# A change to a kernel

A Trainium2 kernel in raw Bass. Each change is traced through the code before it is run; then its result is given, and at the end why.

## The inputs

From the reference program:

~~~python
kernel_name = 'mk_gnn_preln_d2_gnn_r8_2d8234'
_drawn_inputs = setup_inputs
def setup_inputs(seed: int=0):
    np.random.seed(seed)
    _w = jnp.asarray
    def _rec_inputs():
        import jax
        import jax.numpy as jnp
        _gk = jax.random.key(seed)
        x = -8.776e-05 + 1 * jax.random.normal(jax.random.fold_in(_gk, 1), (6250, 512), jnp.float32)
        src = jax.random.randint(jax.random.fold_in(_gk, 2), (100000,), 0, 6250, jnp.int32)
        dst = jnp.minimum((6250 * jax.random.uniform(jax.random.fold_in(_gk, 3), (100000,)) ** 2.0).astype(jnp.int32), 49999)
        _o = jnp.argsort(dst, stable=True)
        src = src[_o]
        dst = dst[_o]
        return (x, src, dst)
    x, src, dst = _rec_inputs()
    def _L0_gnn_setup():
        import jax, jax.numpy as jnp
        import numpy as np
        N_NODES = 1250
        N_EDGES = 20000
        D_IN = 512
        D_OUT = 512
        key = jax.random.key(seed)
        k1, k2, k3 = jax.random.split(key, 3)
        x = jax.random.normal(k1, (N_NODES, D_IN), dtype=jnp.float32)
        W = jax.random.normal(k2, (D_IN, D_OUT), dtype=jnp.float32) * (1.0 / np.sqrt(D_IN))
        b = jnp.zeros((D_OUT,), dtype=jnp.float32)
        edge_index = jax.random.randint(k3, (2, N_EDGES), 0, N_NODES, dtype=jnp.int32)
        return {'x': x, 'W': W, 'b': b, 'edge_index': edge_index}
    _L0_gnn_all = _L0_gnn_setup()
    _L0_gnn_in = {k: v for k, v in _L0_gnn_all.items() if k in ('W', 'b')}
    del _L0_gnn_all
    def _L1_gnn_setup():
        import jax, jax.numpy as jnp
        import numpy as np
        LN_EPS = 1e-05
        key = jax.random.key(seed)
        k1, k2, k3, k4 = jax.random.split(key, 4)
        N, D, E = (1250, 512, 18750)
        scale = 1.0 / np.sqrt(D)
        return {'node_feature': jax.random.normal(k1, (N, D), dtype=jnp.float32), 'edge_index': jax.random.randint(k2, (2, E), 0, N, dtype=jnp.int64), 'ln_gamma': jnp.ones((D,), dtype=jnp.float32), 'ln_beta': jnp.zeros((D,), dtype=jnp.float32), 'w_l': jax.random.normal(k3, (D, D), dtype=jnp.float32) * scale, 'b_l': jnp.zeros((D,), dtype=jnp.float32), 'w_r': jax.random.normal(k4, (D, D), dtype=jnp.float32) * scale}
    _L1_gnn_all = _L1_gnn_setup()
    _L1_gnn_in = {k: v for k, v in _L1_gnn_all.items() if k in ('ln_gamma', 'ln_beta', 'w_l', 'b_l', 'w_r')}
    del _L1_gnn_all
    return {'x': x, 'src': src, 'dst': dst, 'L0_gnn_W': _L0_gnn_in['W'], 'L0_gnn_b': _L0_gnn_in['b'], 'L1_gnn_ln_gamma': _L1_gnn_in['ln_gamma'], 'L1_gnn_ln_beta': _L1_gnn_in['ln_beta'], 'L1_gnn_w_l': _L1_gnn_in['w_l'], 'L1_gnn_b_l': _L1_gnn_in['b_l'], 'L1_gnn_w_r': _L1_gnn_in['w_r']}
def setup_inputs(seed=0):
    import zlib
    import numpy as np
    out = dict(_drawn_inputs(seed))
    spreads = {'L0_gnn_b': (0.0, 0.1),
     'L1_gnn_ln_gamma': (1.0, 0.2),
     'L1_gnn_ln_beta': (0.0, 0.1),
     'L1_gnn_b_l': (0.0, 0.1)}
    factors = {}
    for name, (base, spread) in spreads.items():
        noise = np.random.default_rng([zlib.crc32(name.encode()), seed]).standard_normal(out[name].shape)
        drawn = base * np.exp(spread * noise) if base else spread * noise
        out[name] = jnp.asarray(drawn.astype(out[name].dtype))
    for name, factor in factors.items():
        out[name] = (out[name] * factor).astype(out[name].dtype)
    return out
~~~

## The kernel

This version passes the check below. Parts that the changes do not touch are left out, as marked.

~~~python
from contextlib import ExitStack
import concourse.bass as bass
from concourse import mybir
ALU = mybir.AluOpType
ACT = mybir.ActivationFunctionType
F32 = mybir.dt.float32
F16 = mybir.dt.float16
I32 = mybir.dt.int32
U32 = mybir.dt.uint32
P = 128
QUAD = 4
RING = 16
RQ = RING // QUAD
SQ = 8
EPS = 1e-5
UP = 2048.0
HIST_COLS = 40
X_GROUP = 7
def ds(start, size):
    return bass.ds(start, size)
def gnn_kernel(nc, x, src, dst, W0, b0, gamma, beta, w_l, b_l, w_r, out):
    N, D = x.shape
    E = src.shape[0]
    KC = D // P
    NT = (N + P - 1) // P
    LAST = N - (NT - 1) * P
    NB = (E + P - 1) // P
    FULLB = E // P
    BC = (NB + P - 1) // P
    NQ = (NB + QUAD - 1) // QUAD
    STEPS = NQ + NT - 1
    GROUPS = (NB + RING - 1) // RING
    HP = 125
    HC = E // HP
    CHUNKS = HC // HIST_COLS
    XG = NT // X_GROUP
    DIG = NT + P
    assert HP * HC == E and CHUNKS * HIST_COLS == HC and XG * X_GROUP == NT and D == 512
    table = [nc.dram_tensor(f"table{n}", [NT * P, 2 * D], F16, kind="Internal").ap() for n in range(2)]
    xT_dram = nc.dram_tensor("xT_dram", [NT * P, D], F32, kind="Internal").ap()
    with ExitStack() as ctx:
        def sb(name, shape, dt):
            return ctx.enter_context(nc.sbuf_tensor(name, shape, dt))
        def bank(name):
            return ctx.enter_context(nc.psum_tensor(name, [P, 512], F32))
        def sem(name):
            return ctx.enter_context(nc.semaphore(name))
        nodes = sb("nodes", [P, NT * D], F32)
        nodes16 = nodes[:, :].bitcast(F16)
        ring = sb("ring", [P, RING * 2 * D], F16)
        sel = sb("sel", [P, SQ * QUAD * P], F16)
        weights = sb("weights", [P, 3 * KC * D], F32)
        w0_sb, wl_sb, wr_sb = (weights[:, n * KC * D:(n + 1) * KC * D] for n in range(3))
        b0_sb = sb("b0_sb", [P, D], F32)
        Bl = sb("Bl", [P, D], F32)
        Br = sb("Br", [P, D], F32)
        work = sb("work", [P, 13 * D], F32)
        def wk(n):
            return work[:, n * D:(n + 1) * D]
        agg = work[:, 0:2 * D]
        aggT, act_sum, x1, g1, zs = wk(2), wk(3), wk(4), wk(5), wk(6)
        zT = work[:, 7 * D:9 * D]
        beta_b = act_sum
        stage = work[:, 9 * D:11 * D].bitcast(F16)
        res = work[:, 9 * D:11 * D]
        xin = work[:, 11 * D:13 * D]
        t32 = work[:, 0:2 * D]
        dstT = sb("dstT", [P, NQ * QUAD], F32)
        srcT = sb("srcT", [P, NQ * QUAD], U32)
        idx = sb("idx", [P, 2 * RING], U32)
        iotaf = sb("iotaf", [P, P], F32)
        tile0 = sb("tile0", [P, NT], F32)
        thr = sb("thr", [P, 1], F32)
        ident = sb("ident", [P, P], F32)
# ... lines 75 to 78 left out
        eps = sb("eps", [P, 1], F32)
        one_c = sb("one_c", [P, 1], F32)
        gcol = sb("gcol", [P, KC], F32)
        bcol = sb("bcol", [P, KC], F32)
        mv0 = sb("mv0", [P, NT, 2], F32)
        cnt = sb("cnt", [P, NT], F32)
        cols = sb("cols", [P, 10, NT], F32)
        deg, sdeg, dinv, sdx, rstd0, scale0, bias0, dinv_up, cinv_up, has = (cols[:, n, :] for n in range(10))
        be_c = sb("be_c", [P, 1], F32)
        be_i = sb("be_i", [1, NT + 1], I32)
        st = sb("st", [P, 12], F32)
        mv = sb("mv", [P, 4], F32)
        rs = sb("rs", [P, 12], F32)
        natd = sel[:, 0:2 * BC * P].bitcast(I32)
        nats = sel[:, 2 * BC * P:4 * BC * P].bitcast(I32)
        natf = weights[:, 0:2 * BC * P]
# ... lines 95 to 97 left out
        iotax = weights[:, KC * D:KC * D + DIG * HIST_COLS // 2].bitcast(F16)
        onehot = ring[:, :]
        OH = DIG * HIST_COLS
        stats0 = ring[:, 2 * OH:2 * OH + 12 * NT].bitcast(F32).rearrange("p (t s) -> p t s", s=6)
        hcnt = work[0:NT, 12 * D:12 * D + P]
        onesf = work[:, 12 * D + P:12 * D + 2 * P]
        last_lane = work[:, 12 * D + 2 * P:12 * D + 3 * P]
        wnat = work[:, 4 * HC:4 * HC + 4 * D]
        aggp = ctx.enter_context(nc.psum_tensor("aggp", [P, 2 * 512], F32))
        trp, outp, ztp, misc, misc2 = (bank(n) for n in ("trp", "outp", "ztp", "misc", "misc2"))
        outs = (outp, misc)
        ld_d125, ld_nat, ld_w, ld_small = (sem(n) for n in ("ld_d125", "ld_nat", "ld_w", "ld_small"))
        ld_x = [sem(f"ld_x{g}") for g in range(XG)]
        consts, natz, nat_cast, nat_tr, nat_cp = (sem(n) for n in ("consts", "natz", "nat_cast", "nat_tr", "nat_cp"))
        digits, oh_made, oh_used, hist = (sem(n) for n in ("digits", "oh_made", "oh_used", "hist"))
        dchain, cnt_ok, deg_ok, sdeg_ok, var_ok, sdx_ok, scale_ok = (
            sem(n) for n in ("dchain", "cnt_ok", "deg_ok", "sdeg_ok", "var_ok", "sdx_ok", "scale_ok"))
        bcast, be_ok, be_row, meta = (sem(n) for n in ("bcast", "be_ok", "be_row", "meta"))
        t_made, split0, t1_stored = (sem(n) for n in ("t_made", "split0", "t1_stored"))
        wl_ld, w_tr, w_cp, beta_made, bias_mm, w_done = (
            sem(n) for n in ("wl_ld", "w_tr", "w_cp", "beta_made", "bias_mm", "w_done"))
        got = [[sem(f"got{l}_{j}") for j in range(RING)] for l in range(2)]
        def two(name):
            return [sem(f"{name}{l}") for l in range(2)]
# ... lines 122 to 129 left out
        passed, passed_v = sem("passed"), sem("passed_v")
        vchain = sem("vchain")
        block = ctx.enter_context(nc.Block())
        @block.sync
        def _(sp):
            sp.dma_start(d125[0:HP, :], dst.rearrange("(p c) -> p c", p=HP)).then_inc(ld_d125, 16)
            sp.wait_ge(natz, 2)
            whole = (BC - 1) * P
            for nat, e in ((natd, dst), (nats, src)):
                sp.dma_start(nat[:, 0:whole].rearrange("p (c l) -> p c l", l=P),
                             e[0:whole * P].rearrange("(c p l) -> p c l", p=P, l=P)).then_inc(ld_nat, 16)
                sp.dma_start(nat[0:FULLB - whole, whole:whole + P],
                             e[whole * P:FULLB * P].rearrange("(p l) -> p l", l=P)).then_inc(ld_nat, 16)
                sp.dma_start(nat[FULLB - whole:NB - whole, whole:whole + E - FULLB * P],
                             e[FULLB * P:E].rearrange("(p l) -> p l", p=1)).then_inc(ld_nat, 16)
            sp.dma_start(b0_sb[:, :], b0.rearrange("(a d) -> a d", a=1).broadcast_to((P, D))).then_inc(ld_small, 16)
            sp.dma_start(Br[:, :], b_l.rearrange("(a d) -> a d", a=1).broadcast_to((P, D))).then_inc(ld_small, 16)
            with nc.allow_non_contiguous_dma("512 numbers, once"):
                sp.dma_start(gcol[:, :], gamma.rearrange("(c p) -> p c", p=P)).then_inc(ld_small, 16)
                sp.dma_start(bcol[:, :], beta.rearrange("(c p) -> p c", p=P)).then_inc(ld_small, 16)
            for g in range(XG):
                t0 = g * X_GROUP
                n = X_GROUP if g < XG - 1 else X_GROUP - 1
                sp.dma_start(nodes[:, t0 * D:(t0 + n) * D].rearrange("p (t d) -> p t d", d=D),
                             x[t0 * P:(t0 + n) * P, :].rearrange("(t p) d -> p t d", p=P)).then_inc(ld_x[g], 16)
                if g == XG - 1:
                    sp.wait_ge(consts, 1)
                    sp.dma_start(nodes[0:LAST, (NT - 1) * D:NT * D], x[(NT - 1) * P:N, :]).then_inc(ld_x[g], 16)
            sp.wait_ge(hist, 1)
            sp.dma_start(w0_sb[:, :].rearrange("p (c n) -> p c n", n=D),
                         W0.rearrange("(c p) n -> p c n", p=P)).then_inc(ld_w, 16)
            for n, w in enumerate((w_l, w_r)):
                if n == 1:
                    sp.wait_ge(w_tr, KC)
                sp.dma_start(wnat.rearrange("p (c n) -> p c n", n=D),
                             w.rearrange("(c p) n -> p c n", p=P)).then_inc(wl_ld, 16)
            for g in range(XG):
                sp.wait_ge(split0, X_GROUP * (g + 1))
                t0 = g * X_GROUP
                sp.dma_start(table[0][t0 * P:(t0 + X_GROUP) * P, :].rearrange("(t p) c -> p t c", p=P),
                             nodes16[:, t0 * 2 * D:(t0 + X_GROUP) * 2 * D].rearrange("p (t c) -> p t c", c=2 * D)
                             ).then_inc(t1_stored, 16)
            for l in range(2):
                with sp.Fori(0, GROUPS) as g:
                    for j in range(RING):
                        sp.wait_ge(got[l][j], g * 16 + 16)
                        if j % QUAD == QUAD - 1:
                            sp.sem_inc(arrived[l], 1)
        @block.gpsimd
        def _(pool):
            pool.memset(natd, -1).then_inc(natz, 1)
            pool.memset(nats, 0).then_inc(natz, 1)
            pool.iota(iotax[:, 0:NT * HIST_COLS], [[1, NT], [0, HIST_COLS]], base=0, channel_multiplier=0,
                      allow_small_or_imprecise_dtypes=True).then_inc(digits, 1)
            pool.iota(iotax[:, NT * HIST_COLS:], [[1, P], [0, HIST_COLS]], base=0, channel_multiplier=0,
                      allow_small_or_imprecise_dtypes=True).then_inc(digits, 1)
            pool.memset(nodes[:, (NT - 1) * D:NT * D], 0.0).then_inc(consts, 1)
            for t, v in ((ident, 0.0), (ident16, 0.0), (zero16, 0.0), (onesf, 1.0), (last_lane, 1.0), (eps, EPS), (one_c, 1.0)):
                pool.memset(t[:, :], v).then_inc(consts, 1)
            pool.iota(iotaf[:, :], [[1, P]], base=0, channel_multiplier=0,
                      allow_small_or_imprecise_dtypes=True).then_inc(consts, 1)
            pool.iota(tile0[:, :], [[P, NT]], base=0, channel_multiplier=0,
                      allow_small_or_imprecise_dtypes=True).then_inc(consts, 1)
            pool.iota(thr[:, :], [[0, 1]], base=P, channel_multiplier=P,
                      allow_small_or_imprecise_dtypes=True).then_inc(consts, 1)
            pool.wait_ge(consts, 11)
            for m in (ident, ident16):
                pool.affine_select(out=m[:, :], in_=m[:, :], compare_op=ALU.not_equal, fill=1.0,
                                   base=0, pattern=[[-1, P]], channel_multiplier=1).then_inc(consts, 1)
            pool.affine_select(out=last_lane[:, :], in_=last_lane[:, :], compare_op=ALU.is_ge, fill=0.0,
                               base=-(P - 1), pattern=[[0, P]], channel_multiplier=1).then_inc(consts, 1)
            for l in range(2):
                if l == 0:
                    pool.wait_ge(t1_stored, 16 * XG)
                    pool.wait_ge(meta, 2)
                else:
                    pool.wait_ge(t2_stored, 16 * NT)
                    pool.wait_ge(arrived[0], NQ)
                    pool.wait_ge(s_free[0], STEPS + SQ)
                pool.sem_inc(freed[l], RQ)
                def gather_round(g, q):
                    for j in range(RING):
                        if j % QUAD == 0:
                            pool.wait_ge(freed[l], g * RQ + (j // QUAD + 1))
                            pool.sem_inc(passed, 1)
                        if j == 0:
                            pool.tensor_copy(idx[:, q * RING:(q + 1) * RING], srcT[:, ds(g * RING, RING)]).then_inc(idx_set[l], 1)
                            pool.wait_ge(idx_set[l], g + 1)
                            pool.sem_inc(passed, 1)
                        c = q * RING + j
                        pool.indirect_dma_start(
                            out=ring[:, j * 2 * D:(j + 1) * 2 * D], out_offset=None, in_=table[l],
                            in_offset=bass.IndirectOffsetOnAxis(ap=idx[:, c:c + 1], axis=0)).then_inc(got[l][j], 16)
                assert GROUPS % 2 == 1
                with pool.Fori(0, GROUPS - 1, 2) as g:
                    gather_round(g, 0)
                    gather_round(g + 1, 1)
                gather_round(GROUPS - 1, 0)
        def live(T, back, count=NT):
            return not isinstance(T, int) or 0 <= T - back < count
        def tiles(eng, body, first, drain):
            for T in range(first):
                body(T, T % 2)
# ... lines 233 to 237 left out
                body(T, T % 2)
        @block.scalar
        def _(act):
            act.wait_ge(consts, 14)
            for n, w in enumerate((wl_sb, wr_sb)):
                for c in range(KC):
                    act.wait_ge(w_tr, n * KC + c + 1)
                    if n == 0 and c == 0:
                        act.wait_ge(nat_tr, 2 * BC)
                    nc.scalar.activation(w[:, c * D:(c + 1) * D], ztp[:, :], ACT.Copy).then_inc(w_cp, 1)
            act.wait_ge(deg_ok, 1)
            nc.scalar.activation(sdeg, deg, ACT.Sqrt).then_inc(sdeg_ok, 1)
            act.wait_ge(var_ok, NT)
            nc.scalar.activation(sdx, mv0[:, :, 1], ACT.Sqrt, bias=eps[:, :]).then_inc(sdx_ok, 1)
            act.wait_ge(scale_ok, 1)
            def scaled(T, q):
                nc.scalar.activation(t32[:, q * D:(q + 1) * D], nodes[:, ds(T * D, D)], ACT.Relu,
                                     bias=bias0[:, ds(T, 1)], scale=scale0[:, ds(T, 1)]).then_inc(t_made, 1)
            scaled(0, 0)
            scaled(1, 1)
            with act.Fori(2, NT - 1, 2) as T:
                for q in range(2):
                    act.wait_ge(split0, T + q - 1)
                    scaled(T + q, q)
            act.wait_ge(split0, NT - 2)
            scaled(NT - 1, 0)
            def selection(l, T):
                lo = act.value_load(be_i[0:1, ds(T, 1)], min_val=0, max_val=NQ - 1)
                hi = act.value_load(be_i[0:1, ds(T + 1, 1)], min_val=0, max_val=NQ - 1)
                nc.scalar.activation(iota_t[:, :], iotaf[:, :], ACT.Identity, bias=tile0[:, ds(T, 1)]).then_inc(s_iota[l], 1)
                act.wait_ge(s_iota[l], T + 1)
                with act.Fori(lo, hi + 1) as qd:
                    act.wait_ge(s_free[l], qd + T + 1)
                    o = ((qd + T) & 1) * (QUAD * P)
                    for j in range(QUAD):
                        ins = nc.scalar.activation(absd[:, ds(o + j * P, P)], iota_t[:, :], ACT.Abs,
                                                   bias=dstT[:, ds(qd * QUAD + j, 1)], scale=-1.0)
                    ins.then_inc(s_abs[l], 1)
                    act.wait_ge(s_abs[l], qd + T + 1)
                    nc.scalar.activation(sel[:, ds(((qd + T) & (SQ - 1)) * (QUAD * P), QUAD * P)],
                                         absd[:, ds(o, QUAD * P)], ACT.Relu,
                                         bias=one_c[:, :], scale=-1.0).then_inc(s_ready[l], 1)
            def load_x(T, q):
                if live(T, 2):
                    act.wait_ge(tin_used[0], T - 1)
                if live(T, 1):
                    act.wait_ge(tin_ld[0], T * 16)
                rows = LAST if isinstance(T, int) and T == NT - 1 else P
                act.dma_start(xin[0:rows, q * D:(q + 1) * D], x[ds(T * P, rows), :]).then_inc(tin_ld[0], 16)
            def store_table(T, q):
                act.wait_ge(split_ok, T + 1)
                if live(T, 1):
                    act.wait_ge(t2_stored, T * 16)
                act.dma_start(table[1][ds(T * P, P), :], stage[:, q * 2 * D:(q + 1) * 2 * D]).then_inc(t2_stored, 16)
            def store_zT(T, q):
                act.wait_ge(zT_ok, T + 1)
                if live(T, 1):
                    act.wait_ge(zT_stored, T * 16)
                act.dma_start(xT_dram[ds(T * P, P), :], zT[:, q * D:(q + 1) * D]).then_inc(zT_stored, 16)
            def first_phase(T, q):
                if live(T, 3):
                    load_x(T - 3, 1 - q)
                if live(T, 5):
                    store_table(T - 5, 1 - q)
                if live(T, 6):
                    store_zT(T - 6, q)
                if live(T, 0):
                    selection(0, T)
# ... lines 306 to 310 left out
            def load_xT(T, q):
                if live(T, 2):
                    act.wait_ge(mm_done[1], T - 1)
                if live(T, 1):
                    act.wait_ge(tin_ld[1], T * 16)
                act.dma_start(xin[:, q * D:(q + 1) * D], xT_dram[ds(T * P, P), :]).then_inc(tin_ld[1], 16)
            def store_out(T, q):
                act.wait_ge(res_ok[1], T + 1)
                if live(T, 1):
                    act.wait_ge(out_stored, T * 16)
                rows = LAST if isinstance(T, int) and T == NT - 1 else P
                act.dma_start(out[ds(T * P, rows), :], res[0:rows, q * D:(q + 1) * D]).then_inc(out_stored, 16)
            def second_phase(T, q):
                if live(T, 2):
                    load_xT(T - 2, q)
                if live(T, 5):
                    store_out(T - 5, 1 - q)
                if live(T, 0):
                    selection(1, T)
# ... lines 330 to 335 left out
        def _(pe):
            pe.wait_ge(consts, 14)
            pe.wait_ge(nat_cast, 2)
            for k in range(2 * BC):
                bk = (misc, misc2)[k % 2]
                if k >= 2:
                    pe.wait_ge(nat_cp, k - 1)
                pe.transpose(bk[:, 0:P], natf[:, k * P:(k + 1) * P], ident[:, :]).then_inc(nat_tr, 1)
            pe.wait_ge(nat_cp, 2 * BC)
            ends = dstT[:, 0:NQ * QUAD].rearrange("p (q j) -> p q j", j=QUAD)[:, 0:NQ - 1, QUAD - 1]
            pe.matmul(outp[:, 0:NQ - 1], last_lane[:, :], ends, start=True, stop=True).then_inc(bcast, 1)
            pe.wait_ge(meta, 1)
            for k in range(CHUNKS):
                pe.wait_ge(oh_made, k + 1)
                o = (k % 2) * OH
                v = onehot[0:HP, o:o + OH].rearrange("p (v c) -> p v c", c=HIST_COLS)
                for c in range(HIST_COLS):
                    mm = pe.matmul(misc[0:NT, 0:P], v[:, 0:NT, c], v[:, NT:DIG, c],
                                   start=(k == 0 and c == 0), stop=(k == CHUNKS - 1 and c == HIST_COLS - 1))
                mm.then_inc(oh_used, 1)
            pe.wait_ge(hist, 1)
            pe.transpose(misc2[:, 0:NT], hcnt, ident[0:NT, 0:NT]).then_inc(cnt_ok, 1)
            pe.wait_ge(be_ok, 1)
            pe.matmul(misc[0:1, 0:NT], be_c[0:NT, :], ident[0:NT, 0:NT], start=True, stop=True,
                      skip_group_check=True).then_inc(be_row, 1)
            for n in range(2):
                pe.wait_ge(wl_ld, 16 * (n + 1))
                for c in range(KC):
                    if n or c:
                        pe.wait_ge(w_cp, n * KC + c)
                    for r in range(KC):
                        mm = pe.transpose(ztp[:, r * P:(r + 1) * P], wnat[:, r * D + c * P:r * D + (c + 1) * P], ident[:, :])
                    mm.then_inc(w_tr, 1)
            pe.wait_ge(beta_made, KC)
            pe.wait_ge(w_cp, 2 * KC)
            for w, bk in ((wl_sb, outp), (wr_sb, trp)):
                for c in range(KC):
                    mm = pe.matmul(bk[:, :], beta_b[:, c * P:(c + 1) * P], w[:, c * D:(c + 1) * D],
                                   start=(c == 0), stop=(c == KC - 1))
                mm.then_inc(bias_mm, 1)
            pe.wait_ge(ld_w, 16)
            pe.wait_ge(split0, NT)
            def gathered(l, T, q):
                a = aggp[:, q * 512:(q + 1) * 512]
                lo = pe.value_load(be_i[0:1, ds(T, 1)], min_val=0, max_val=NQ - 1)
                hi = pe.value_load(be_i[0:1, ds(T + 1, 1)], min_val=0, max_val=NQ - 1)
                if live(T, 2):
                    pe.wait_ge(agg_out[l], T - 1)
                def quad(qd, first):
                    pe.wait_ge(arrived[l], qd + 1)
                    pe.wait_ge(s_ready[l], qd + T + 1)
                    o = ((qd + T) & (SQ - 1)) * (QUAD * P)
                    r = (qd & (RQ - 1)) * (QUAD * 2 * D)
                    for j in range(QUAD):
                        s = sel[:, ds(o + j * P, P)]
                        mm = pe.matmul(a, s, ring[:, ds(r + j * 2 * D, D)], start=first and j == 0, stop=False,
                                       skip_group_check=True)
                        if not first and j == 0:
                            mm.then_inc(freed[l], 1)
                        mm = pe.matmul(a, s, ring[:, ds(r + j * 2 * D + D, D)], start=False, stop=False,
                                       skip_group_check=True)
                    mm.then_inc(s_free[l], 1)
                quad(lo, True)
                with pe.If(lo < hi):
                    with pe.Fori(lo + 1, hi + 1) as qd:
                        quad(qd, False)
                if l == 0:
                    pe.matmul(a, ident16[:, :], nodes16[:, ds(T * 2 * D, D)], start=False, stop=False, skip_group_check=True)
                    mm = pe.matmul(a, ident16[:, :], nodes16[:, ds(T * 2 * D + D, D)], start=False, stop=True,
                                   skip_group_check=True)
                else:
                    mm = pe.matmul(a, ident16[:, :], zero16[:, 0:1].broadcast_to((P, D)), start=False, stop=True, skip_group_check=True)
                mm.then_inc(agg_done[l], 1)
            def turn_agg(l, T, q):
                pe.wait_ge(agg_out[l], T + 1)
                if live(T, 1):
                    pe.wait_ge(aggT_ok[l], T)
                for c in range(KC):
                    mm = pe.transpose(trp[:, c * P:(c + 1) * P], agg[:, q * D + c * P:q * D + (c + 1) * P], ident[:, :])
                mm.then_inc(agg_tr[l], 1)
            def project(l, T, q, w, more=None):
                pe.wait_ge(aggT_ok[l], T + 1)
                if live(T, 2):
                    pe.wait_ge(mm_read[l], T - 1)
                out2 = outs[q]
                for c in range(KC):
                    mm = pe.matmul(out2[:, :], aggT[:, c * P:(c + 1) * P], w[:, c * D:(c + 1) * D],
                                   start=(c == 0), stop=(c == KC - 1 and more is None))
                if more is not None:
                    pe.wait_ge(tin_ld[l], T * 16 + 16)
                    for c in range(KC):
                        mm = pe.matmul(out2[:, :], xin[:, q * D + c * P:q * D + (c + 1) * P], more[:, c * D:(c + 1) * D],
                                       start=False, stop=(c == KC - 1))
                mm.then_inc(mm_done[l], 1)
            def turn_z(T):
                pe.wait_ge(split_ok, T + 1)
                if live(T, 1):
                    pe.wait_ge(zT_ok, T)
                for c in range(KC):
                    mm = pe.transpose(ztp[:, c * P:(c + 1) * P], zs[:, c * P:(c + 1) * P], ident[:, :])
                mm.then_inc(z_tr, 1)
            def first_phase(T, q):
                if live(T, 0):
                    gathered(0, T, q)
                if live(T, 4):
                    turn_z(T - 4)
                if live(T, 2):
                    project(0, T - 2, q, w0_sb)
                if live(T, 1):
                    turn_agg(0, T - 1, 1 - q)
# ... lines 446 to 453 left out
            pe.wait_ge(agg_out[0], NT)
            pe.wait_ge(w_done, 2 * KC)
            tiles(pe, second_phase, 6, 2)
        @block.vector
        def _(dve):
            v = nc.vector
            link_n = [0]
            def link(ins, sem_=dchain):
                link_n[0] += 1
                ins.then_inc(dchain, 1)
                dve.wait_ge(dchain, link_n[0])
            dve.wait_ge(ld_nat, 96)
            v.tensor_copy(natf[:, 0:BC * P], natd).then_inc(nat_cast, 1)
            v.tensor_copy(natf[:, BC * P:2 * BC * P], nats).then_inc(nat_cast, 1)
            for k in range(2 * BC):
                bk = (misc, misc2)[k % 2]
                dve.wait_ge(nat_tr, k + 1)
                to = dstT if k < BC else srcT
                b = (k % BC) * P
                n = min(P, NQ * QUAD - b)
                v.tensor_copy(to[:, b:b + n], bk[:, 0:n]).then_inc(nat_cp, 1)
            dve.wait_ge(nat_cp, 2 * BC)
            v.memset(be_i[0:1, 0:1], 0).then_inc(meta, 1)
            v.memset(be_c[:, :], 0.0).then_inc(meta, 1)
            dve.wait_ge(ld_d125, 16)
            v.tensor_scalar(dig_i[0:HP, 0:HC], d125[0:HP, :], 7, None, ALU.arith_shift_right).then_inc(digits, 1)
            v.tensor_scalar(dig_i[0:HP, HC:2 * HC], d125[0:HP, :], P - 1, None, ALU.bitwise_and).then_inc(digits, 1)
            dve.wait_ge(digits, 4)
            v.tensor_copy(dig[0:HP, :], dig_i[0:HP, :]).then_inc(digits, 1)
# ... lines 483 to 491 left out
                        iotax[0:HP, a * HIST_COLS:(a + n) * HIST_COLS].rearrange("p (v c) -> p v c", c=HIST_COLS),
                        ALU.is_equal)
                ins.then_inc(oh_made, 1)
            dve.wait_ge(oh_used, CHUNKS)
            v.tensor_copy(hcnt, misc[0:NT, 0:P]).then_inc(hist, 1)
            dve.wait_ge(bcast, 1)
            v.tensor_scalar(act_sum[:, 0:NQ - 1], outp[:, 0:NQ - 1], thr[:, :], 0.0, ALU.is_lt, ALU.add,
                            accum_out=be_c[:, 0:1]).then_inc(be_ok, 1)
            dve.wait_ge(be_ok, 1)
            dve.wait_ge(cnt_ok, 1)
            link(v.tensor_copy(cnt[:, :], misc2[:, 0:NT]))
            v.tensor_scalar(deg, cnt[:, :], 1.0, None, ALU.add).then_inc(deg_ok, 1)
            dve.wait_ge(be_row, 1)
            v.tensor_copy(be_i[0:1, 1:NT + 1], misc[0:1, 0:NT]).then_inc(be_row, 1)
            link(v.tensor_scalar(has, cnt[:, :], 1.0, None, ALU.min))
            link(v.tensor_scalar(cinv_up, cnt[:, :], 1.0, None, ALU.max))
            link(v.reciprocal(cinv_up, cinv_up))
            link(v.tensor_scalar(cinv_up, cinv_up, 1.0 / UP, None, ALU.mult))
            dve.wait_ge(ld_small, 64)
            for c in range(KC):
                v.tensor_scalar(beta_b[:, c * P:(c + 1) * P], onesf[:, :], bcol[:, c:c + 1], None,
                                ALU.mult).then_inc(beta_made, 1)
            for T in range(NT):
                if T % X_GROUP == 0:
                    g = T // X_GROUP
                    dve.wait_ge(ld_x[g], 32 if g == XG - 1 else 16)
                link(v.bn_stats(stats0[:, T, :], nodes[:, T * D:(T + 1) * D]))
                v.bn_aggr(mv0[:, T, :], stats0[:, T, :]).then_inc(var_ok, 1)
            dve.wait_ge(sdeg_ok, 1)
            link(v.reciprocal(dinv, sdeg))
            link(v.tensor_scalar(dinv_up, dinv, 1.0 / UP, None, ALU.mult))
            dve.wait_ge(sdx_ok, 1)
            link(v.reciprocal(rstd0, sdx))
            link(v.tensor_tensor(scale0, rstd0, dinv, ALU.mult))
            link(v.tensor_scalar(scale0, scale0, UP, None, ALU.mult))
            v.scalar_tensor_tensor(bias0, mv0[:, :, 0], -1.0, scale0, ALU.mult, ALU.mult).then_inc(scale_ok, 1)
            with dve.Fori(0, NT) as T:
                dve.wait_ge(t_made, T + 1)
                t = t32[:, ds((T % 2) * D, D)]
                v.tensor_copy(nodes16[:, ds(T * 2 * D, D)], t).then_inc(vchain, 1)
                dve.wait_ge(vchain, T + 1)
                v.tensor_tensor(nodes16[:, ds(T * 2 * D + D, D)], t, nodes16[:, ds(T * 2 * D, D)],
                                ALU.subtract).then_inc(split0, 1)
            dve.wait_ge(bias_mm, 2)
            link(v.tensor_copy(Bl[:, :], outp[:, :]))
            link(v.tensor_tensor(Br[:, :], trp[:, :], Br[:, :], ALU.add))
            for w, up in ((wl_sb, 1.0), (wr_sb, 1.0 / UP)):
                for c in range(KC):
                    v.tensor_scalar(w[:, c * D:(c + 1) * D], w[:, c * D:(c + 1) * D], gcol[:, c:c + 1], up,
                                    ALU.mult, ALU.mult).then_inc(w_done, 1)
            def evacuate(l, T, q, by):
                dve.wait_ge(agg_done[l], T + 1)
                if live(T, 2):
                    dve.wait_ge(agg_tr[l], T - 1)
                v.tensor_scalar(agg[:, q * D:(q + 1) * D], aggp[:, q * 512:(q + 1) * 512], by[:, ds(T, 1)], None,
                                ALU.mult).then_inc(agg_out[l], 1)
            def copy_aggT(l, T):
                dve.wait_ge(agg_tr[l], T + 1)
                if live(T, 1):
                    dve.wait_ge(mm_done[l], T)
                v.tensor_copy(aggT, trp[:, :]).then_inc(aggT_ok[l], 1)
            def copy_zT(T, q):
                dve.wait_ge(z_tr, T + 1)
                if live(T, 2):
                    dve.wait_ge(zT_stored, (T - 1) * 16)
                v.tensor_copy(zT[:, q * D:(q + 1) * D], ztp[:, :]).then_inc(zT_ok, 1)
            y, v2, t2, u2 = (rs[:, 2 * n:2 * n + 2] for n in range(4))
            NEWTON = 3
            def norms(T, q):
                n = [0]
                def then(ins):
                    n[0] += 1
                    ins.then_inc(v0, 1)
                    dve.wait_ge(v0, T * LINKS + n[0])
# ... lines 566 to 588 left out
                n[0] += 1
                v.scalar_tensor_tensor(nodes[:, ds(T * D, D)], g1, y[:, 0:1], x1, ALU.mult, ALU.add).then_inc(res_ok[0], 1)
                if live(T, 2):
                    dve.wait_ge(t2_stored, (T - 1) * 16)
# ... lines 593 to 598 left out
            LINKS = 12 + 3 * NEWTON
            v0 = sem("v0")
            def first_phase(T, q):
                if live(T, 0):
                    evacuate(0, T, q, dinv_up)
                if live(T, 4):
                    copy_zT(T - 4, q)
                if live(T, 3):
                    norms(T - 3, 1 - q)
                if live(T, 1):
                    copy_aggT(0, T - 1)
            def result(T, q):
                dve.wait_ge(mm_done[1], T + 1)
                v.scalar_tensor_tensor(act_sum, Bl[:, :], has[:, ds(T, 1)], outs[q][:, :], ALU.mult, ALU.add).then_inc(mm_read[1], 1)
                dve.wait_ge(mm_read[1], T + 1)
                v.tensor_tensor(x1, act_sum, Br[:, :], ALU.add).then_inc(tin_used[1], 1)
                dve.wait_ge(tin_used[1], T + 1)
                if live(T, 2):
# ... lines 617 to 630 left out
_INS = ['x', 'src', 'dst', 'L0_gnn_W', 'L0_gnn_b', 'L1_gnn_ln_gamma', 'L1_gnn_ln_beta', 'L1_gnn_w_l', 'L1_gnn_b_l', 'L1_gnn_w_r']
def kernel(**inputs):
# ... lines 633 to 638 left out
    for name in _INS:
        a = _np.ascontiguousarray(inputs[name])
        arrays[f"in_{name}_dram"] = a
        args.append(nc.dram_tensor(f"in_{name}_dram", a.shape, _mybir.dt.from_np(a.dtype), kind="ExternalInput").ap())
    shape = inputs['x'].shape
    out = nc.dram_tensor("out_0_dram", shape, _mybir.dt.float32, kind="ExternalOutput").ap()
# ... lines 645 to 648 left out
~~~

## The check

Each version is built for the chip and then run in the instruction-level simulator with its race detector on. The run must end, and the outputs must be finite and agree with the reference within bounds. A version can fail by a data race, a semaphore race, a deadlock, NaN or inf, wrong values, a read of memory that it has not written, or a refusal by the build. The simulator fills memory that was never written with NaN and refuses most reads of bytes that still belong to an earlier tile. The race detector takes semaphore waits and drains, with what follows from them, as order. Queue order serves between TensorE's matmuls and transposes, except in the row-tile case below; on another engine it does not order a compute instruction's write after an earlier compute instruction's read, whatever the distance. It also counts as data races, when nothing orders them, two engines on one PSUM bank and 32-partition quadrant, reads included; two matmuls from different row tiles of one tiling mode into one bank and quadrant; and two Pool instructions in which different Q7 cores both read or both write the same 16 partitions, the cores being counted from each operand's start partition. A wait on an engine's compute instruction covers its earlier compute instructions. Most reads of SBUF or PSUM bytes last written under another tensor's name are refused, padding included.

## Change 1, to the kernel above

~~~diff
--- before.py
+++ after.py
@@ -64,7 +64,7 @@
         stage = work[:, 9 * D:11 * D].bitcast(F16)
         res = work[:, 9 * D:11 * D]
         xin = work[:, 11 * D:13 * D]
-        t32 = work[:, 0:2 * D]
+        t32 = work[:, 0:4 * D]
         dstT = sb("dstT", [P, NQ * QUAD], F32)
         srcT = sb("srcT", [P, NQ * QUAD], U32)
         idx = sb("idx", [P, 2 * RING], U32)
@@ -80,10 +80,9 @@
         one_c = sb("one_c", [P, 1], F32)
         gcol = sb("gcol", [P, KC], F32)
         bcol = sb("bcol", [P, KC], F32)
-        mv0 = sb("mv0", [P, NT, 2], F32)
         cnt = sb("cnt", [P, NT], F32)
-        cols = sb("cols", [P, 10, NT], F32)
-        deg, sdeg, dinv, sdx, rstd0, scale0, bias0, dinv_up, cinv_up, has = (cols[:, n, :] for n in range(10))
+        cols = sb("cols", [P, 12, NT], F32)
+        deg, sdeg, dinv, sdx, rstd0, scale0, bias0, dinv_up, cinv_up, has, sum0, ssq0 = (cols[:, n, :] for n in range(12))
         be_c = sb("be_c", [P, 1], F32)
         be_i = sb("be_i", [1, NT + 1], I32)
         st = sb("st", [P, 12], F32)
@@ -98,11 +97,11 @@
         iotax = weights[:, KC * D:KC * D + DIG * HIST_COLS // 2].bitcast(F16)
         onehot = ring[:, :]
         OH = DIG * HIST_COLS
-        stats0 = ring[:, 2 * OH:2 * OH + 12 * NT].bitcast(F32).rearrange("p (t s) -> p t s", s=6)
         hcnt = work[0:NT, 12 * D:12 * D + P]
         onesf = work[:, 12 * D + P:12 * D + 2 * P]
         last_lane = work[:, 12 * D + 2 * P:12 * D + 3 * P]
-        wnat = work[:, 4 * HC:4 * HC + 4 * D]
+        wnat = work[:, 4 * D:12 * D]
+        nmean0 = bias0
         aggp = ctx.enter_context(nc.psum_tensor("aggp", [P, 2 * 512], F32))
         trp, outp, ztp, misc, misc2 = (bank(n) for n in ("trp", "outp", "ztp", "misc", "misc2"))
         outs = (outp, misc)
@@ -110,10 +109,10 @@
         ld_x = [sem(f"ld_x{g}") for g in range(XG)]
         consts, natz, nat_cast, nat_tr, nat_cp = (sem(n) for n in ("consts", "natz", "nat_cast", "nat_tr", "nat_cp"))
         digits, oh_made, oh_used, hist = (sem(n) for n in ("digits", "oh_made", "oh_used", "hist"))
-        dchain, cnt_ok, deg_ok, sdeg_ok, var_ok, sdx_ok, scale_ok = (
-            sem(n) for n in ("dchain", "cnt_ok", "deg_ok", "sdeg_ok", "var_ok", "sdx_ok", "scale_ok"))
+        dchain, cnt_ok, deg_ok, sdeg_ok, mean_ok, var_ok, sdx_ok, scale_ok = (
+            sem(n) for n in ("dchain", "cnt_ok", "deg_ok", "sdeg_ok", "mean_ok", "var_ok", "sdx_ok", "scale_ok"))
         bcast, be_ok, be_row, meta = (sem(n) for n in ("bcast", "be_ok", "be_row", "meta"))
-        t_made, split0, t1_stored = (sem(n) for n in ("t_made", "split0", "t1_stored"))
+        t_made, hi_made, split0, t1_stored = (sem(n) for n in ("t_made", "hi_made", "split0", "t1_stored"))
         wl_ld, w_tr, w_cp, beta_made, bias_mm, w_done = (
             sem(n) for n in ("wl_ld", "w_tr", "w_cp", "beta_made", "bias_mm", "w_done"))
         got = [[sem(f"got{l}_{j}") for j in range(RING)] for l in range(2)]
@@ -130,6 +129,20 @@
         passed, passed_v = sem("passed"), sem("passed_v")
         vchain = sem("vchain")
         block = ctx.enter_context(nc.Block())
+        def by_fours(eng, body):
+            assert NT % 4 == 1
+            for T in range(4):
+                slot[0] = T
+                body(T)
+            with eng.Fori(1, NT // 4) as four:
+                for q in range(4):
+                    slot[0] = q
+                    body(four * 4 + q)
+            slot[0] = 0
+            body(NT - 1)
+        slot = [0]
+        def t32_of(T):
+            return t32[:, slot[0] * D:(slot[0] + 1) * D]
         @block.sync
         def _(sp):
             sp.dma_start(d125[0:HP, :], dst.rearrange("(p c) -> p c", p=HP)).then_inc(ld_d125, 16)
@@ -159,9 +172,7 @@
             sp.dma_start(w0_sb[:, :].rearrange("p (c n) -> p c n", n=D),
                          W0.rearrange("(c p) n -> p c n", p=P)).then_inc(ld_w, 16)
             for n, w in enumerate((w_l, w_r)):
-                if n == 1:
-                    sp.wait_ge(w_tr, KC)
-                sp.dma_start(wnat.rearrange("p (c n) -> p c n", n=D),
+                sp.dma_start(wnat[:, n * KC * D:(n + 1) * KC * D].rearrange("p (c n) -> p c n", n=D),
                              w.rearrange("(c p) n -> p c n", p=P)).then_inc(wl_ld, 16)
             for g in range(XG):
                 sp.wait_ge(split0, X_GROUP * (g + 1))
@@ -198,6 +209,10 @@
                                    base=0, pattern=[[-1, P]], channel_multiplier=1).then_inc(consts, 1)
             pool.affine_select(out=last_lane[:, :], in_=last_lane[:, :], compare_op=ALU.is_ge, fill=0.0,
                                base=-(P - 1), pattern=[[0, P]], channel_multiplier=1).then_inc(consts, 1)
+            def high(T):
+                pool.wait_ge(t_made, T + 1)
+                pool.tensor_copy(nodes16[:, ds(T * 2 * D, D)], t32_of(T)).then_inc(hi_made, 1)
+            by_fours(pool, high)
             for l in range(2):
                 if l == 0:
                     pool.wait_ge(t1_stored, 16 * XG)
@@ -238,29 +253,47 @@
                 body(T, T % 2)
         @block.scalar
         def _(act):
+            act.wait_ge(ld_nat, 96)
+            nc.scalar.activation(natf[:, 0:BC * P], natd, ACT.Copy).then_inc(nat_cast, 1)
+            nc.scalar.activation(natf[:, BC * P:2 * BC * P], nats, ACT.Copy).then_inc(nat_cast, 1)
+            for k in range(2 * BC):
+                bk = (trp, ztp)[k % 2]
+                act.wait_ge(nat_tr, k + 1)
+                to = dstT if k < BC else srcT
+                b = (k % BC) * P
+                n = min(P, NQ * QUAD - b)
+                nc.scalar.activation(to[:, b:b + n], bk[:, 0:n], ACT.Copy).then_inc(nat_cp, 1)
             act.wait_ge(consts, 14)
-            for n, w in enumerate((wl_sb, wr_sb)):
-                for c in range(KC):
-                    act.wait_ge(w_tr, n * KC + c + 1)
-                    if n == 0 and c == 0:
-                        act.wait_ge(nat_tr, 2 * BC)
-                    nc.scalar.activation(w[:, c * D:(c + 1) * D], ztp[:, :], ACT.Copy).then_inc(w_cp, 1)
+            passes = [0]
+            def summed(T, func, into, **more):
+                unused = passes[0] % 2 * 512
+                if passes[0] >= 2:
+                    act.wait_ge(var_ok, passes[0] - 1)
+                passes[0] += 1
+                nc.scalar.activation(aggp[:, unused:unused + D], nodes[:, T * D:(T + 1) * D], func,
+                                     accum_out=into[:, T:T + 1], **more).then_inc(var_ok, 1)
+            for g in range(XG):
+                act.wait_ge(ld_x[g], 32 if g == XG - 1 else 16)
+                t0 = g * X_GROUP
+                for T in range(t0, t0 + X_GROUP):
+                    summed(T, ACT.Copy, sum0)
+                act.wait_ge(var_ok, passes[0])
+                nc.scalar.activation(nmean0[:, t0:t0 + X_GROUP], sum0[:, t0:t0 + X_GROUP], ACT.Copy,
+                                     scale=-1.0 / D).then_inc(mean_ok, 1)
+                act.wait_ge(mean_ok, g + 1)
+                for T in range(t0, t0 + X_GROUP):
+                    summed(T, ACT.Square, ssq0, bias=nmean0[:, T:T + 1])
+            act.wait_ge(var_ok, 2 * NT)
+            nc.scalar.activation(sdx, ssq0, ACT.Sqrt, bias=eps[:, :], scale=1.0 / D).then_inc(sdx_ok, 1)
             act.wait_ge(deg_ok, 1)
             nc.scalar.activation(sdeg, deg, ACT.Sqrt).then_inc(sdeg_ok, 1)
-            act.wait_ge(var_ok, NT)
-            nc.scalar.activation(sdx, mv0[:, :, 1], ACT.Sqrt, bias=eps[:, :]).then_inc(sdx_ok, 1)
             act.wait_ge(scale_ok, 1)
-            def scaled(T, q):
-                nc.scalar.activation(t32[:, q * D:(q + 1) * D], nodes[:, ds(T * D, D)], ACT.Relu,
+            def scaled(T):
+                if live(T, 4):
+                    act.wait_ge(split0, T - 3)
+                nc.scalar.activation(t32_of(T), nodes[:, ds(T * D, D)], ACT.Relu,
                                      bias=bias0[:, ds(T, 1)], scale=scale0[:, ds(T, 1)]).then_inc(t_made, 1)
-            scaled(0, 0)
-            scaled(1, 1)
-            with act.Fori(2, NT - 1, 2) as T:
-                for q in range(2):
-                    act.wait_ge(split0, T + q - 1)
-                    scaled(T + q, q)
-            act.wait_ge(split0, NT - 2)
-            scaled(NT - 1, 0)
+            by_fours(act, scaled)
             def selection(l, T):
                 lo = act.value_load(be_i[0:1, ds(T, 1)], min_val=0, max_val=NQ - 1)
                 hi = act.value_load(be_i[0:1, ds(T + 1, 1)], min_val=0, max_val=NQ - 1)
@@ -337,14 +370,13 @@
             pe.wait_ge(consts, 14)
             pe.wait_ge(nat_cast, 2)
             for k in range(2 * BC):
-                bk = (misc, misc2)[k % 2]
+                bk = (trp, ztp)[k % 2]
                 if k >= 2:
                     pe.wait_ge(nat_cp, k - 1)
                 pe.transpose(bk[:, 0:P], natf[:, k * P:(k + 1) * P], ident[:, :]).then_inc(nat_tr, 1)
             pe.wait_ge(nat_cp, 2 * BC)
             ends = dstT[:, 0:NQ * QUAD].rearrange("p (q j) -> p q j", j=QUAD)[:, 0:NQ - 1, QUAD - 1]
             pe.matmul(outp[:, 0:NQ - 1], last_lane[:, :], ends, start=True, stop=True).then_inc(bcast, 1)
-            pe.wait_ge(meta, 1)
             for k in range(CHUNKS):
                 pe.wait_ge(oh_made, k + 1)
                 o = (k % 2) * OH
@@ -358,23 +390,26 @@
             pe.wait_ge(be_ok, 1)
             pe.matmul(misc[0:1, 0:NT], be_c[0:NT, :], ident[0:NT, 0:NT], start=True, stop=True,
                       skip_group_check=True).then_inc(be_row, 1)
-            for n in range(2):
-                pe.wait_ge(wl_ld, 16 * (n + 1))
-                for c in range(KC):
-                    if n or c:
-                        pe.wait_ge(w_cp, n * KC + c)
-                    for r in range(KC):
-                        mm = pe.transpose(ztp[:, r * P:(r + 1) * P], wnat[:, r * D + c * P:r * D + (c + 1) * P], ident[:, :])
-                    mm.then_inc(w_tr, 1)
-            pe.wait_ge(beta_made, KC)
-            pe.wait_ge(w_cp, 2 * KC)
-            for w, bk in ((wl_sb, outp), (wr_sb, trp)):
-                for c in range(KC):
-                    mm = pe.matmul(bk[:, :], beta_b[:, c * P:(c + 1) * P], w[:, c * D:(c + 1) * D],
-                                   start=(c == 0), stop=(c == KC - 1))
-                mm.then_inc(bias_mm, 1)
             pe.wait_ge(ld_w, 16)
             pe.wait_ge(split0, NT)
+            def turn_weights():
+                pe.wait_ge(wl_ld, 32)
+                for n in range(2):
+                    for c in range(KC):
+                        k = n * KC + c
+                        if k >= 2:
+                            pe.wait_ge(w_cp, k - 1)
+                        for r in range(KC):
+                            o = (n * KC + r) * D + c * P
+                            mm = pe.transpose((ztp, outp)[k % 2][:, r * P:(r + 1) * P], wnat[:, o:o + P], ident[:, :])
+                        mm.then_inc(w_tr, 1)
+                pe.wait_ge(beta_made, KC)
+                pe.wait_ge(w_cp, 2 * KC)
+                for w, bk in ((wl_sb, outp), (wr_sb, trp)):
+                    for c in range(KC):
+                        mm = pe.matmul(bk[:, :], beta_b[:, c * P:(c + 1) * P], w[:, c * D:(c + 1) * D],
+                                       start=(c == 0), stop=(c == KC - 1))
+                    mm.then_inc(bias_mm, 1)
             def gathered(l, T, q):
                 a = aggp[:, q * 512:(q + 1) * 512]
                 lo = pe.value_load(be_i[0:1, ds(T, 1)], min_val=0, max_val=NQ - 1)
@@ -437,6 +472,8 @@
             def first_phase(T, q):
                 if live(T, 0):
                     gathered(0, T, q)
+                if isinstance(T, int) and T == 0:
+                    turn_weights()
                 if live(T, 4):
                     turn_z(T - 4)
                 if live(T, 2):
@@ -462,17 +499,6 @@
                 link_n[0] += 1
                 ins.then_inc(dchain, 1)
                 dve.wait_ge(dchain, link_n[0])
-            dve.wait_ge(ld_nat, 96)
-            v.tensor_copy(natf[:, 0:BC * P], natd).then_inc(nat_cast, 1)
-            v.tensor_copy(natf[:, BC * P:2 * BC * P], nats).then_inc(nat_cast, 1)
-            for k in range(2 * BC):
-                bk = (misc, misc2)[k % 2]
-                dve.wait_ge(nat_tr, k + 1)
-                to = dstT if k < BC else srcT
-                b = (k % BC) * P
-                n = min(P, NQ * QUAD - b)
-                v.tensor_copy(to[:, b:b + n], bk[:, 0:n]).then_inc(nat_cp, 1)
-            dve.wait_ge(nat_cp, 2 * BC)
             v.memset(be_i[0:1, 0:1], 0).then_inc(meta, 1)
             v.memset(be_c[:, :], 0.0).then_inc(meta, 1)
             dve.wait_ge(ld_d125, 16)
@@ -492,53 +518,51 @@
                         iotax[0:HP, a * HIST_COLS:(a + n) * HIST_COLS].rearrange("p (v c) -> p v c", c=HIST_COLS),
                         ALU.is_equal)
                 ins.then_inc(oh_made, 1)
+            dve.wait_ge(sdx_ok, 1)
+            link(v.reciprocal(rstd0, sdx))
+            link(v.tensor_scalar(rstd0, rstd0, UP, None, ALU.mult))
             dve.wait_ge(oh_used, CHUNKS)
             v.tensor_copy(hcnt, misc[0:NT, 0:P]).then_inc(hist, 1)
             dve.wait_ge(bcast, 1)
-            v.tensor_scalar(act_sum[:, 0:NQ - 1], outp[:, 0:NQ - 1], thr[:, :], 0.0, ALU.is_lt, ALU.add,
+            dve.wait_ge(hist, 1)
+            v.tensor_scalar(t32[:, 0:NQ - 1], outp[:, 0:NQ - 1], thr[:, :], 0.0, ALU.is_lt, ALU.add,
                             accum_out=be_c[:, 0:1]).then_inc(be_ok, 1)
-            dve.wait_ge(be_ok, 1)
             dve.wait_ge(cnt_ok, 1)
             link(v.tensor_copy(cnt[:, :], misc2[:, 0:NT]))
             v.tensor_scalar(deg, cnt[:, :], 1.0, None, ALU.add).then_inc(deg_ok, 1)
             dve.wait_ge(be_row, 1)
             v.tensor_copy(be_i[0:1, 1:NT + 1], misc[0:1, 0:NT]).then_inc(be_row, 1)
+            dve.wait_ge(sdeg_ok, 1)
+            link(v.reciprocal(dinv, sdeg))
+            link(v.tensor_tensor(scale0, rstd0, dinv, ALU.mult))
+            v.tensor_tensor(bias0, nmean0, scale0, ALU.mult).then_inc(scale_ok, 1)
+            link(v.tensor_scalar(dinv_up, dinv, 1.0 / UP, None, ALU.mult))
             link(v.tensor_scalar(has, cnt[:, :], 1.0, None, ALU.min))
             link(v.tensor_scalar(cinv_up, cnt[:, :], 1.0, None, ALU.max))
             link(v.reciprocal(cinv_up, cinv_up))
             link(v.tensor_scalar(cinv_up, cinv_up, 1.0 / UP, None, ALU.mult))
-            dve.wait_ge(ld_small, 64)
-            for c in range(KC):
-                v.tensor_scalar(beta_b[:, c * P:(c + 1) * P], onesf[:, :], bcol[:, c:c + 1], None,
-                                ALU.mult).then_inc(beta_made, 1)
-            for T in range(NT):
-                if T % X_GROUP == 0:
-                    g = T // X_GROUP
-                    dve.wait_ge(ld_x[g], 32 if g == XG - 1 else 16)
-                link(v.bn_stats(stats0[:, T, :], nodes[:, T * D:(T + 1) * D]))
-                v.bn_aggr(mv0[:, T, :], stats0[:, T, :]).then_inc(var_ok, 1)
-            dve.wait_ge(sdeg_ok, 1)
-            link(v.reciprocal(dinv, sdeg))
-            link(v.tensor_scalar(dinv_up, dinv, 1.0 / UP, None, ALU.mult))
-            dve.wait_ge(sdx_ok, 1)
-            link(v.reciprocal(rstd0, sdx))
-            link(v.tensor_tensor(scale0, rstd0, dinv, ALU.mult))
-            link(v.tensor_scalar(scale0, scale0, UP, None, ALU.mult))
-            v.scalar_tensor_tensor(bias0, mv0[:, :, 0], -1.0, scale0, ALU.mult, ALU.mult).then_inc(scale_ok, 1)
-            with dve.Fori(0, NT) as T:
-                dve.wait_ge(t_made, T + 1)
-                t = t32[:, ds((T % 2) * D, D)]
-                v.tensor_copy(nodes16[:, ds(T * 2 * D, D)], t).then_inc(vchain, 1)
-                dve.wait_ge(vchain, T + 1)
-                v.tensor_tensor(nodes16[:, ds(T * 2 * D + D, D)], t, nodes16[:, ds(T * 2 * D, D)],
+            def low(T):
+                dve.wait_ge(hi_made, T + 1)
+                v.tensor_tensor(nodes16[:, ds(T * 2 * D + D, D)], t32_of(T), nodes16[:, ds(T * 2 * D, D)],
                                 ALU.subtract).then_inc(split0, 1)
-            dve.wait_ge(bias_mm, 2)
-            link(v.tensor_copy(Bl[:, :], outp[:, :]))
-            link(v.tensor_tensor(Br[:, :], trp[:, :], Br[:, :], ALU.add))
-            for w, up in ((wl_sb, 1.0), (wr_sb, 1.0 / UP)):
+            by_fours(dve, low)
+            def copy_weights():
+                for n, w in enumerate((wl_sb, wr_sb)):
+                    for c in range(KC):
+                        k = n * KC + c
+                        dve.wait_ge(w_tr, k + 1)
+                        v.tensor_copy(w[:, c * D:(c + 1) * D], (ztp, outp)[k % 2][:, :]).then_inc(w_cp, 1)
+                dve.wait_ge(ld_small, 64)
                 for c in range(KC):
-                    v.tensor_scalar(w[:, c * D:(c + 1) * D], w[:, c * D:(c + 1) * D], gcol[:, c:c + 1], up,
-                                    ALU.mult, ALU.mult).then_inc(w_done, 1)
+                    v.tensor_scalar(beta_b[:, c * P:(c + 1) * P], onesf, bcol[:, c:c + 1], None,
+                                    ALU.mult).then_inc(beta_made, 1)
+                dve.wait_ge(bias_mm, 2)
+                link(v.tensor_copy(Bl[:, :], outp[:, :]))
+                link(v.tensor_tensor(Br[:, :], trp[:, :], Br[:, :], ALU.add))
+                for w, up in ((wl_sb, 1.0), (wr_sb, 1.0 / UP)):
+                    for c in range(KC):
+                        v.tensor_scalar(w[:, c * D:(c + 1) * D], w[:, c * D:(c + 1) * D], gcol[:, c:c + 1], up,
+                                        ALU.mult, ALU.mult).then_inc(w_done, 1)
             def evacuate(l, T, q, by):
                 dve.wait_ge(agg_done[l], T + 1)
                 if live(T, 2):
@@ -601,6 +625,8 @@
             def first_phase(T, q):
                 if live(T, 0):
                     evacuate(0, T, q, dinv_up)
+                if isinstance(T, int) and T == 0:
+                    copy_weights()
                 if live(T, 4):
                     copy_zT(T - 4, q)
                 if live(T, 3):
~~~

### Trace

**1. Hunks in order.**
- `t32` grows to `work[:, 0:2048]`.
- `mv0` and `stats0` go. `cols` gains `sum0` and `ssq0`, and `nmean0` aliases `bias0`.
- `wnat` becomes `work[:, 2048:6144]`, holding both matrices.
- `mean_ok`, `hi_made`, `by_fours` and `t32_of` are new.
- SP drops `wait_ge(w_tr, KC)`.
- Pool gains `high`, which makes the fp16 high half.
- Scalar takes the index casts and copies (banks `trp`, `ztp`), then the row statistics (writing `aggp`), and a four-slot `scaled`.
- PE moves the index transposes to `trp`/`ztp`, drops the `meta` wait, and moves the weight transposes and bias products into `turn_weights`, called after `gathered(0, 0, q)`.
- Vector loses the index copies and statistics, keeps `low`, and moves weight and bias work into `copy_weights`, called after `evacuate(0, 0, ...)`.

**2. Sizes.** N=6250 gives NT=49, LAST=106, KC=4, BC=7, NQ=196 and XG=7. `work` has 6656 columns. `t32` ends at 2048 and `wnat` at 6144. `hcnt`, `onesf` and `last_lane` lie at 6144 to 6528, so these views are disjoint.

**3. Index work.** Scalar waits `ld_nat` 96 and casts int32 to fp32 with Copy in SBUF. PE waits `nat_cast` 2. For k=0 and 1 it writes `trp` and `ztp`; at k=2 it waits `nat_cp` 1, and at k=13 `nat_cp` 12, so a bank's previous copy is finished each time. PE then waits 14 before reading `dstT`. Can Pool read `srcT` early now that `meta` no longer implies the copies? Its `high` waits `t_made`, a Scalar increment placed after those copies, so `srcT` is ready.

**4. Removed `meta` wait on PE.** `misc` was formerly read by Vector's index copies. Those copies now use `trp`/`ztp`, and `nat_cp` 14 is awaited. The `be_c` memset precedes the `oh_made` increments, which lead through `oh_used` and `hist` to the accumulator write. The scratch write to `t32[:, 0:195]` comes after `dve.wait_ge(hist, 1)`, so Vector's earlier reads of those columns have ended.

**5. Statistics.** `summed` writes fp32 into one `aggp` bank, which is legal for Scalar. Pass 2 waits `var_ok` 1 and pass 97 waits 96: the bank's previous user each time. After group g, `mean_ok` g+1 orders the bias read. `sdx` waits 98, equal to 2·49. The last tile waits `ld_x[6]` 32, and its DMA followed `consts`. Algebra: `sqrt(sum((x-mean)^2)/512 + eps)`, then `rstd0*UP`, times `dinv`; `bias0 = -mean*scale0`. These match the old values. `link` separates the dependent Vector steps.

**6. Does the new `sdx_ok` wait on Vector close a cycle?** Scalar needs only `nat_tr`, `consts` and `ld_x` before it. SP issues every x load before its `hist` wait, and the `nat_tr` transposes need nothing from Vector. There is no cycle.

**7. `by_fours`.** T runs 0 to 3, then four=1..11 gives 4..47, then 48. `scaled(4)` waits `split0` 1; T=20 waits 17; T=48 waits 45, the slot's previous user 44. Pool waits `t_made` T+1, Vector waits `hi_made` T+1, and `split0` follows both readers. Pool overwrites the x bytes only after Scalar's read is complete. Pool touches SBUF only.

**8. Weight loads and aliases.** Both loads follow `hist`, and PE waits `wl_ld` 32. Can `load_x(0, 0)`, which writes columns 5632 to 6144, hit unread `wnat`? Scalar reaches it after `selection(0, 2)`. By the dst distribution tile 0 has about 28 quads, and tile 2 ends near quad 48, so its last wait is near `s_free` 51, eight of which are head start. That needs about 43 PE steps, past `turn_weights`. PE passed `beta_made` there as well, so the `onesf` reads are over before `load_x(1, 1)`. The `x1`, `zs` and `stage` writes are on Vector after `bias_mm` 2, hence after the transposes.

**9. Inside `turn_weights`.** k=0 writes `ztp` and k=1 writes `outp`. k=2 waits `w_cp` 1 and k=7 waits 6; Vector copies the other bank meanwhile. `beta_b` overlays `t32` slot 3, whose readers finished before PE passed `split0` 49 and hence before `agg_done` 1. The bias products go to `outp` and `trp` after `w_cp` 8, then raise `bias_mm`.

**10. Who protects `trp` after `bias_mm`?** Vector's order is now `evacuate(0, 0)`, which increments `agg_out[0]` to 1, then `copy_weights`, which waits `bias_mm` 2 and runs `v.tensor_tensor(Br[:, :], trp[:, :], Br[:, :], ALU.add)`. PE's order is `turn_weights`, then T=1: `gathered(0, 1, 1)` and `turn_agg(0, 0, 0)`. The latter does `pe.wait_ge(agg_out[l], T + 1)`, that is 1, already met before `copy_weights` began. `live(0, 1)` is false, so the `aggT_ok` wait is absent. Then `pe.transpose(trp[:, ...])` writes the bank.

**11. Could `gathered(0, 1)` supply the order?** `live(1, 2)` is false, so `agg_out` is not awaited. It waits `arrived` (SP, fed by Pool's gathers) and `s_ready` (Scalar). Pool's gathers wait `freed` from PE; Scalar's `selection` waits `s_free` and its own semaphores. At T=1 `load_x`, `store_table` and `store_zT` are all dead. None of these depends on a Vector instruction after `bias_mm`. Vector's next signals, `w_done` and `agg_out` 2, are not awaited by PE before this write. Formerly the `Br` read preceded `evacuate(0, 0)`, so `agg_out` 1 covered it; the move breaks that.

**12. `outp` and `ztp`.** `project(0, 0)` writes `outp` at T=2 after `aggT_ok` 1, a Vector signal later than the `Bl` copy, so that bank is ordered. `turn_z(0)` comes after `w_cp` 8. Only `trp` is exposed.

**13. Weighing.** The Trainium skill's PSUM page states that engines must be guarded by bank and quadrant, and that the hardware does not arbitrate. The thirteen or so quads of tile 1 likely separate the accesses in time, but time is not order for the detector. The left-out lines of `norms` and `second_phase` come later. The forecast is a data race on `trp`, between Vector's `Br` read and PE's first `turn_agg` write.

Verdict before the run: it fails with a data race (chance of passing: 7 in 100).

### Result

The version failed with a data race.

~~~text
PsumBankConflict: PSUM bank conflict (core 0): PE WRITE(trp) and the earlier DVE READ(trp) both use PSUM bank 2, partitions 0-31, and nothing orders them: the earlier instruction is DVE instruction #124 and engine PE is only synchronized with DVE instructions through #122.
Prior Instruction I-8943 : DVE TensorTensor wait:S[dchain]>=11 out=[dt.float32@Br_set:[[512, 128], [1, 512]]] in=[dt.float32@trp_set:[[512, 128], [1, 512]], dt.float32@Br_set:[[512, 128], [1, 512]]] op=AluOpType.add  update:S[dchain]++1
Current Instruction I-4856 :  PE Matmult wait:S[agg_out0]>=1 out=[dt.float32@trp_set:[[512, 128], [1, 128]]] in=[dt.float32@ident_set:[[128, 128], [1, 128]], dt.float32@work_set:[[6656, 128], [1, 128]]] start_tensor_calc=True stop_tensor_calc=True is_transpose=True tile_size=(128, 128) tile_position=(0, 0) 
~~~

## Trying a fix

Steps 10 and 11 found this fault. DVE #124 is the `Br` TensorTensor reading `trp`; PE's transpose waits only `agg_out0` 1 and is synchronized with DVE through #122. PE must await a Vector signal placed after that read; `w_done` 1 is the first.

~~~diff
--- before.py
+++ after.py
@@ -480,4 +480,6 @@
                     project(0, T - 2, q, w0_sb)
                 if live(T, 1):
+                    if isinstance(T, int) and T == 1:
+                        pe.wait_ge(w_done, 1)
                     turn_agg(0, T - 1, 1 - q)
             def second_phase(T, q):
~~~

`w_done` 1 comes from a Vector instruction behind the `Br` read and its `dchain` wait, so the first `trp` overwrite is ordered. Vector needs only `bias_mm` 2 to get there, which PE raised in `turn_weights` at T=0, so no cycle forms. The uncounted `w_done` increments follow the counted one on Vector. Later tiles keep the `aggT_ok` order. The remaining risk is a later fault that the first one hid, in the `work` aliases or left-out lines; it looks small. Chance of passing: 90 in 100.

The patched version passed the check.

The pass confirms that one signal behind the `Br` read was missing and that no second fault lay behind it in the simulator; the patched version was not run on a chip. The wait cures the fault. It holds the first `turn_agg` until the `Br` read and the first weight scaling have ended; the other seven scalings are not awaited. `dchain` 12, raised by the read itself, would be the tighter wait, so `w_done` 1 is not the first signal that would serve. The forecast's "Vector needs only `bias_mm` 2" is false: `copy_weights` also waits `w_tr` and `ld_small` 64, both met before PE passes `beta_made`.

## Why change 1 failed

The deciding rule is that two engines on one PSUM bank and quadrant need an order, reads included. It stands in the check's text and in the Trainium skill's PSUM page, where an actual overlap is a hardware error.

Before the change the `Br` read preceded `evacuate` on Vector, so the wait in `turn_agg` covered it.

On a chip about thirteen quads of tile 1's matmuls likely separate the two accesses; not run.

The trace in hindsight. The forecast was right, and by the real cause. Steps 10 and 11 decided it, and they hold. Step 6 says that Scalar needs only `nat_tr`, `consts` and `ld_x`, and so leaves out its wait on `ld_nat`; that wait needs nothing from Vector, so the conclusion stands. Recounted: 2·49 = 98 for `var_ok`, `scaled` at T=48 waits 45, and by the dst distribution tile 1 spans about quads 27 to 39. The first run stopped at `trp`; the patched version ran to the end and passed, so the later lines, step 8's `wnat` and `xin` alias among them, raised no fault there. Step 8 rested on an estimated quad count. The left-out parts of `norms` and `second_phase` were not used for the finding.

To carry over. When a PSUM access is moved behind the instruction whose semaphore used to cover it, check the next access to that bank and quadrant by another engine, the first trips included, where `live` guards drop waits.
